# A change to a kernel

A Trainium2 kernel in raw Bass. Each change is traced through the code before it is run; then its result is given, and at the end why.

## The inputs

From the reference program:

~~~python
kernel_name = 'mk_gps_d1_gnn_r32_877eb1'
~~~

The reference program's inputs, by name, type and shape:

~~~text
x: float32 [625, 768]
src: int32 [10625]
dst: int32 [10625]
L0_gnn_W1s: float32 [768, 768]
L0_gnn_b1s: float32 [768]
L0_gnn_W1d: float32 [768, 768]
L0_gnn_b1d: float32 [768]
L0_gnn_attn1: float32 [8, 96]
L0_gnn_ln1_w: float32 [768]
L0_gnn_ln1_b: float32 [768]
L0_gnn_Wos: float32 [768, 768]
L0_gnn_bos: float32 [768]
L0_gnn_Wod: float32 [768, 768]
L0_gnn_bod: float32 [768]
L0_gnn_attno: float32 [1, 768]
L0_gnn_lno_w: float32 [768]
L0_gnn_lno_b: float32 [768]
L0_mix_qkv_w: float32 [2304, 768]
L0_mix_qkv_b: float32 [2304]
L0_mix_proj_w: float32 [768, 768]
L0_mix_proj_b: float32 [768]
L0_mix_proj_mat: float32 [256, 64]
L0_ffn_gate_weight: float32 [8, 768]
L0_ffn_gate_bias: float32 [8]
L0_ffn_w1: float32 [8, 512, 768]
L0_ffn_w2: float32 [8, 768, 512]
L0_ffn_w3: float32 [8, 512, 768]
L0_ffn_sw1: float32 [512, 768]
L0_ffn_sw2: float32 [768, 512]
L0_ffn_sw3: float32 [512, 768]
~~~

## The kernel

This version passes the check below. Parts that the changes do not touch are left out, as marked.

~~~python
from contextlib import ExitStack
import concourse.bass as bass
from concourse import mybir
ACT = mybir.ActivationFunctionType
ALU = mybir.AluOpType
AX = mybir.AxisListType
F32 = mybir.dt.float32
F32R = mybir.dt.float32r
F16 = mybir.dt.float16
I32 = mybir.dt.int32
N = 625
P = 125
T = N // P
D = 768
KC = D // 128
HALF = D // 2
TP = 626
EDGES = 10625
EP = 128
ET = -(-EDGES // EP)
FULL = EDGES // EP
LAST_ROWS = -(-(EDGES - EP * FULL) // 16) * 16 or EP
SPREAD = 12
G = 5
W = 6
# ... lines 26 to 31 stand in the diff
Z_HEADS = 5
DX = D + HEADS1
MH = 12
MD = 64
MF = 256
EXPERTS = 9
ROUTED = EXPERTS - 1
CAP = 128
DE_SLOTS = 8
PROJ_STEPS = 5 + 2 * T
PROJ_FROM = 66
TREE = N // 2
BL = CAP // 128
JOBS_MIN = -(-2 * N // CAP) // 2 * 2
JOBS = -(-((2 * N + ROUTED * (CAP - 1)) // CAP) // 2) * 2
NB = (JOBS + 2) * BL
INTER = 512
IC = INTER // 128
LN_EPS = 1e-5
NEG = -1.0e30
BIG = 1.0e30
PIECE = 1536
def build(nc, x, src, dst, W1s, b1s, W1d, b1d, attn1, ln1_w, ln1_b, Wos, bos, Wod, bod, attno, lno_w,
          lno_b, qkv_wT, qk_bcols, v_brow, proj_wT, proj_b, proj_matT, gate_wT, gate_bias, moe_w, out):
    ctx = ExitStack()
    with ctx:
        def sem(name):
            return ctx.enter_context(nc.semaphore(name))
        def sb(name, shape, dt, stack=ctx):
            return stack.enter_context(nc.sbuf_tensor(name, shape, dt))
        def zone(tensors):
            with ExitStack() as here:
                return [sb(name, shape, dt, here) for name, shape, dt in tensors]
        def dram(name, shape, dt=F32):
            return nc.dram_tensor(name, shape, dt, kind="Internal").ap()
        WL = [DX, D + 1]
        table_src = [dram(f"table_src{l}", (N, WL[l])) for l in range(2)]
        table_dst = [dram(f"table_dst{l}", (N + 1, WL[l])) for l in range(2)]
        HL = [HEADS1, 1]
        dense_logits = [dram(f"dense_logits{l}", (CELLS, HL[l])) for l in range(2)]
        xf_rows = dram("xf_rows", (N, D))
        y_rows = dram("y_rows", (2 * N + 128, D))
        ident = sb("ident", [128, 128], F32)
        iota_i = sb("iota_i", [128, TP], I32)
        iota_h = sb("iota_h", [128, TP], F16)
# ... lines 77 to 92 left out
        den = sb("den", [P, T, HEADS1], F32)
        rden = sb("rden", [P, T, HEADS1], F32)
        mix_rden = sb("mix_rden", [P, T, MH], F32)
        qk_bias = sb("qk_bias", [128, 2 * KC], F32)
        cw = sb("cw", [P, T, EXPERTS], F32)
        gate_s = sb("gate_s", [P, T, 8], F32)
        gate_k = sb("gate_k", [P, T, 8], F32)
        gate_r = sb("gate_r", [P, T, 8], F32)
        gate_t = sb("gate_t", [P, T, 8], F32)
        gate_g = sb("gate_g", [P, T, 4], F32)
        gate_b = sb("gate_b", [P, 8], F32)
        gate_w_raw = sb("gate_w_raw", [128, KC, 8], F32)
        gate_w_hi = sb("gate_w_hi", [128, KC, 8], F32R)
        gate_w_lo = sb("gate_w_lo", [128, KC, 8], F32R)
        ones_row = sb("ones_row", [1, P], F32)
        token_i = sb("token_i", [P, T, 2, 2], I32)
        token_f = sb("token_f", [P, T, 2, 2], F32)
        empty_i = sb("empty_i", [128, 1], I32)
        empty_f = sb("empty_f", [128, 1], F32)
        choice = sb("choice", [P, 3, T, 2], F32)
        block_hot = sb("block_hot", [P, 2 * T, NB], F32)
        empty_row = sb("empty_row", [128, NB], F32)
        place = sb("place", [P, T, 8], F32)
        step_f = sb("step_f", [P, T, 8], F32)
        routed = sb("routed", [P, T, 8], F32)
        numbers = sb("numbers", [P, 128], F32)
        job_count = sb("job_count", [P, 8], F32)
        job_end = sb("job_end", [P, 9], F32)
        job_cmp = sb("job_cmp", [P, JOBS + 1, 8], F32)
        job_expert_f = sb("job_expert_f", [P, JOBS + 1], F32)
        job_expert = sb("job_expert", [P, JOBS + 1], I32)
        jobs_i = sb("jobs_i", [P, 2], I32)
        blocks_f = sb("blocks_f", [P, T, 8], F32)
        list_block = sb("list_block", [P, T, 8], F32)
        before = sb("before", [P, T + 1, 8], F32)
        lower = sb("lower", [P, P], F32)
        ones = sb("ones", [P, P], F32)
        lst = sb("lst", [128, NB, 4], I32)
        gather_i = sb("gather_i", [128, BL], I32)
        scatter_i = sb("scatter_i", [128, BL], I32)
        counts, rows = zone([("counts", [P, T, N], F32), ("rows", [128, 4, D], F32)])
        (hid,) = zone([("hid", [128, 2, IC, TP], F32R)])
# ... lines 135 to 140 stand in the diff
        xt = sb("xt", [128, T * D], F32)
        xt_v = xt[:, 0:KC * N].rearrange("p (k n) -> p k n", k=KC)
        x2 = xt[0:P, :].rearrange("p (t d) -> p t d", t=T)
        (at,) = zone([("at", [128, 2, KC, TP], F32R)])
        mix_qt, mix_kt, mix_v, mix_kp, mix_kv = zone([
            ("mix_qt", [128, 2, N], F32), ("mix_kt", [128, 2, N], F32), ("mix_v", [P, 2, T, 2, MD + 1], F32),
            ("mix_kp", [P, 2, T, MF], F32), ("mix_kv", [128, 2, 2, MD + 1], F32)])
        de, dl_b, dl_a, dl_c, _, dpt1, tree, elu_o_t, elu_m_t = zone([
            ("de", [P, DE_SLOTS, N], F32), ("dl_b", [128, N * 8], F32), ("dl_a", [128, N * 8], F32), ("dl_c", [128, N * 8], F32),
            ("under_raw", [P, 2 * KC * TP + 4 * KC * HALF + 2 * KC * HALF - DE_SLOTS * N - 3 * N * 8], F32), ("dpt", [P, 4 * N], F32),
            ("tree", [P, TREE * 8], F32), ("elu_o", [P, D], F32), ("elu_m", [P, D], F32)])
        dl1_all = (dl_a, dl_b, dl_c)
        dl1 = tuple(v[0:P, :] for v in dl1_all)
        (atg,) = zone([("atg", [128, 2, KC, CAP], F32R)])
        sb("zone_a", [128, 2 * KC * TP], F32)
        wp0, wp1, wraw0, wraw1, fd_stage = zone([
            ("wp0", [128, 2, KC, HALF], F32R), ("wp1", [128, 2, KC, HALF], F32R),
            ("wraw0", [128, KC, HALF], F32), ("wraw1", [128, KC, HALF], F32), ("fd_stage", [P, T, DX], F32)])
        ring_s, ring_d, hot_s, hot_d = zone([
            ("ring_s", [EP, G, DX], F32), ("ring_d", [EP, G, DX], F32),
            ("hot_s", [EP, G, TP], F16), ("hot_d", [EP, G, TP], F16)])
        _, mix_w, pmt, v_row, mix_qp, mix_out = zone([
            ("under_ring", [P, 2 * G * DX], F32), ("mix_w", [128, 2, KC, 3 * 128], F32),
            ("pmt", [128, MF], F32), ("v_row", [1, D], F32), ("mix_qp", [128, 2, 2, N], F32),
            ("mix_out", [P, T, MH, MD + 1], F32)])
        _, wp8, wraw9, wp9 = zone([
            ("under_ring2", [P, 2 * G * DX], F32), ("wp8", [128, 2, KC, HALF], F32R),
            ("wraw9", [128, KC, HALF], F32), ("wp9", [128, 2, KC, HALF], F32R)])
        _, neg = zone([
            ("under_neg", [P, 6 * KC * HALF + T * DX], F32), ("neg", [128, NEG_W], F32)])
        dl2_all, dpt2, elu_o2, elu_m2 = zone([
            ("dl2", [128, T, N], F32), ("dpt2", [P, 4 * N], F32), ("elu_o2", [P, D], F32), ("elu_m2", [P, D], F32)])
        _, gnn, _, xf = zone([
            ("under_gnn", [P, 2 * G * DX], F32), ("gnn", [P, T, D], F32),
            ("under_xf", [P, 6 * 6 * INTER - 2 * G * DX - 2 * T * D], F32), ("xf", [P, T, D], F32)])
        (we,) = zone([("we", [128, 6, 6 * INTER], F32R)])
        _, eraw, silu = zone([("under_we", [128, 6 * 6 * INTER], F32), ("eraw", [128, 3, PIECE], F32),
                              ("silu", [128, 2, TP], F32)])
        (y_in_all,) = zone([("y_in", [128, T, 2, D], F32)])
        dl2, y_in = dl2_all[0:P], y_in_all[0:P]
        raws = [eraw[:, 0, :], eraw[:, 1, :], eraw[:, 2, :], raw3[:, :], raw4[:, :], raw5[:, :]]
        sb("zone_c", [128, 6 * 6 * INTER + 3 * PIECE + 2 * TP - T * D], F32)
        (wraw8,) = zone([("wraw8", [128, KC, HALF], F32)])
        wp, wraw = [wp0, wp1] * 4 + [wp8, wp9], [wraw0, wraw1] * 4 + [wraw8, wraw9]
        b1_all = sb("b1", [128, T, D], F32)
        b1 = b1_all[0:P]
        ps = ctx.enter_context(nc.psum_tensor("ps", [128, 8, 512], F32))
        x_loaded = [sem(f"x_loaded{t}") for t in range(T)]
        idx_loaded, const_ready, pads_ready = sem("idx_loaded"), sem("const_ready"), sem("pads_ready")
        edge_f_ready, edge_tr_full, idx_ready = sem("edge_f_ready"), sem("edge_tr_full"), sem("idx_ready")
        mix_ones = sem("mix_ones")
        small_loaded = sem("small_loaded")
        rows_loaded = {name: sem("rows_" + name) for name in ("gat1", "ln1", "attn2", "gat2s", "gat2d", "ln2", "proj")}
        ln_var, ln_std, ln_done = sem("ln_var"), sem("ln_std"), sem("ln_done")
        tr_full, tr_hi, tr_lo = sem("tr_full"), sem("tr_hi"), sem("tr_lo")
        raw_loaded = [sem(f"raw_loaded{i}") for i in range(2)]
        w_hi, w_lo = sem("w_hi"), sem("w_lo")
        mm_full, mm_used = sem("mm_full"), sem("mm_used")
        src_written = [sem(f"src_written{l}") for l in range(2)]
        dst_written = [sem(f"dst_written{l}") for l in range(2)]
        pool_turn = sem("pool_turn")
        pool_const = sem("pool_const")
        neg_ready, filled = sem("neg_ready"), [sem(f"filled{l}") for l in range(2)]
        gathered = [sem(f"gathered{j}") for j in range(G)]
        ext_ready, att_scaled = sem("ext_ready"), sem("att_scaled")
        z_ready, mul_ready = [sem(f"z_ready{l}") for l in range(2)], [sem(f"mul_ready{l}") for l in range(2)]
        bias_joined, x_biased = sem("bias_joined"), sem("x_biased")
        z_moved, z2_moved = sem("z_moved"), sem("z2_moved")
        edge_done = [sem(f"edge_done{l}") for l in range(2)]
        scattered = [sem(f"scattered{w}") for w in range(W)]
        hot_square, hot_d_ready = sem("hot_square"), sem("hot_d_ready")
        hot_ready, hot_used, counts_ready = sem("hot_ready"), sem("hot_used"), sem("counts_ready")
        dl_loaded = [[sem(f"dl_loaded{l}_{i}") for i in range((3, T)[l])] for l in range(2)]
        max_ready = [sem(f"max_ready{l}") for l in range(2)]
        exp_ready = [sem(f"exp_ready{l}") for l in range(2)]
        probs_ready = [sem(f"probs_ready{l}") for l in range(2)]
        pt_full = [sem(f"pt_full{l}") for l in range(2)]
        pt_copied = [sem(f"pt_copied{l}") for l in range(2)]
        agg_full = [sem(f"agg_full{l}") for l in range(2)]
        elu_min = [sem(f"elu_min{l}") for l in range(2)]
        elu_max = [sem(f"elu_max{l}") for l in range(2)]
        elu_exp = [sem(f"elu_exp{l}") for l in range(2)]
        out_ready = [sem(f"out_ready{l}") for l in range(2)]
        mixc_loaded = sem("mixc_loaded")
        mixw_loaded = [sem(f"mixw_loaded{i}") for i in range(2)]
        mix_full, mix_used = sem("mix_full"), sem("mix_used")
# ... lines 227 to 232 stand in the diff
        dispatch_const, xf_stored = sem("dispatch_const"), sem("xf_stored")
        routed_ready, place_full, place_read = sem("routed_ready"), sem("place_full"), sem("place_read")
        jobs_ready, entries_ready, list_full, list_ready = (sem(n) for n in ("jobs_ready", "entries_ready", "list_full", "list_ready"))
        landed = sem("landed")
        gather_i_ready, scatter_i_ready = sem("gather_i_ready"), sem("scatter_i_ready")
        xg_loaded, ht_full = sem("xg_loaded"), sem("ht_full")
        tg_full, tg_hi, tg_lo, w1_used = sem("tg_full"), sem("tg_hi"), sem("tg_lo"), sem("w1_used")
        y_loaded = [sem(f"y_loaded{t}") for t in range(T)]
        sum_done = sem("sum_done")
        up_hi, up_lo, w2_hi, w2_lo = (sem(n) for n in ("up_hi", "up_lo", "w2_hi", "w2_lo"))
        up_full, silu_done, hid_f, hid_hi, hid_lo = (sem(n) for n in
            ("up_full", "silu_done", "hid_f", "hid_hi", "hid_lo"))
        down_full, down_used = sem("down_full"), sem("down_used")
        out_stored = sem("out_stored")
        step = sem("step")
        astep = sem("astep")
        def pt_psum(u):
            return ps[0:P, 2 * (u % 2):2 * (u % 2) + 2, :].rearrange("p a b -> p (a b)")[:, 512 - 4 * P:512 + P]
        z_ps = ps[:, 7, 0:Z_HEADS * DH1]
        z2_ps = ps[:, 6:8, :].rearrange("p a b -> p (a b)")[:, 0:D]
        def tr_psum(n, t):
            if n == 0:
                b = 2 * ((t + 2) % 4)
            elif n == 1:
                b = 6
            else:
                b = 2 * (t % 2) if n == 3 else 4
            return (ps[:, b:b + 2, :].rearrange("p a b -> p (a b)")[:, 512 - 4 * P:512 + 2 * P]
                    .rearrange("p (k n) -> p k n", k=KC))
        def first(g):
            return isinstance(g, int) and g == 0
        def jobs(eng, start, body, finish):
            start()
            for g in range(2):
                body(g)
            with eng.Fori(1, JOBS_MIN // 2) as m:
                for parity in range(2):
                    body(2 * m + parity)
            eng.wait_ge(jobs_ready, 1)
            count = eng.value_load(jobs_i[0:1, 0:1], min_val=JOBS_MIN, max_val=JOBS)
            with eng.Fori(JOBS_MIN // 2, JOBS // 2) as m:
# ... lines 274 to 287 left out
        cell_rows = [[dense_logits[l][t * P * N:(t * P + 128) * N, :].rearrange("(p s) h -> p (s h)", p=128) for t in range(T)]
# ... lines 289 to 303 left out
        def _(sp):
# ... lines 305 to 330 left out
            def store_table(l, n):
                table, rows_of, written = ((table_src[l], fs, src_written[l]), (table_dst[l], fd_stage, dst_written[l]))[n]
                for t in range(T):
# ... lines 334 to 337 left out
                    if n == 1 and t == 0:
                        sp.dma_start(table[N:N + 1, :], rows_of[0:1, 0, 0:WL[l]]).then_inc(written, 16)
# ... lines 340 to 398 left out
            def store_xf():
                for t in range(T):
                    sp.wait_ge(ln_done, 2 * T + t + 1)
                    for a, b in PARTS:
                        sp.dma_start(xf_rows[t * P + a:t * P + b, :], xf[a:b, t, :]).then_inc(xf_stored, 16)
            sp.wait_ge(mm_used, 50)
            for q in range(6):
# ... lines 406 to 409 left out
                if q >= 4:
                    sp.wait_ge(up_lo, q - 3)
                load_piece(ROUTED, q, q % 4)
            def load_pieces(g, qs):
                at_job = slice(g, g + 1) if isinstance(g, int) else bass.ds(g, 1)
                e = sp.value_load(job_expert[0:1, at_job], min_val=0, max_val=ROUTED)
                for q in qs:
# ... lines 417 to 419 left out
                    elif not first(g):
                        sp.wait_ge(up_lo, 4 * g + q + 1)
                    elif q < 2:
                        sp.wait_ge(w2_lo, q + 1)
                    else:
                        sp.wait_ge(up_lo, q + 1)
# ... lines 426 to 450 left out
        def _(pool):
            pool.memset(ident[:, :], 0.0).then_inc(const_ready, 1)
            pool.wait_ge(const_ready, 1)
            pool.affine_select(out=ident[:, :], in_=ident[:, :], compare_op=ALU.not_equal, fill=1.0, base=0,
                               pattern=[[-1, 128]], channel_multiplier=1).then_inc(const_ready, 1)
            pool.iota(iota_i[:, :], pattern=[[1, TP]], base=0, channel_multiplier=0).then_inc(const_ready, 1)
            pool.memset(eps_ln[:, :], LN_EPS).then_inc(const_ready, 1)
            pool.iota(edge_i[:, 0, :], pattern=[[1, EP]], base=0, channel_multiplier=0)
            pool.iota(edge_i[:, 1, :], pattern=[[0, EP]], base=N, channel_multiplier=0).then_inc(pads_ready, 1)
# ... lines 460 to 463 left out
            pool.iota(empty_i[:, :], pattern=[[0, 1]], base=2 * N + 1, channel_multiplier=1)
# ... lines 465 to 540 left out
        def _(act):
# ... lines 542 to 549 left out
            def transposed_hi(n, t):
                cols = slice(t * P, (t + 1) * P)
                act.wait_ge(tr_full, n * T + t + 1)
                if n == 0:
                    act.copy(xt_v[:, :, cols], tr_psum(n, t))
                act.copy(at[:, 0, :, cols], tr_psum(n, t)).then_inc(tr_hi, 1)
            def weights_hi(qs):
                for q in qs:
# ... lines 558 to 560 left out
                    act.copy(wp[q][:, 0, :, :], wraw[q][:, :, :]).then_inc(w_hi, 1)
# ... lines 562 to 583 left out
            def rows_of_dst(t):
# ... lines 585 to 589 left out
                act.copy(z_ps, ring_d[:, t % G, 0:Z_HEADS * DH1]).then_inc(z_moved, 1)
# ... lines 591 to 596 left out
            for c in range(T):
                act.copy(counts[:, c, 0:512], ps[0:P, c, :])
                b, o = (5, c * 113) if c < 4 else (6, 0)
                last = act.copy(counts[:, c, 512:N], ps[0:P, b, o:o + 113])
            last.then_inc(counts_ready, 1)
            def dense(l):
                H = HL[l]
                pt = dpt1 if l == 0 else dpt2
                def exps(u):
# ... lines 606 to 614 left out
                    act.activation(o, i, ACT.Exp, bias=mxv[:, c, h:h + 1]).then_inc(exp_ready[l], 1)
                def copy_probs(v):
# ... lines 617 to 620 left out
                    act.copy(pt[:, m * N:(m + 1) * N], pt_psum(v)).then_inc(pt_copied[l], 1)
                if l == 1:
# ... lines 623 to 626 left out
                    for c in range(T + 1):
                        if c < T:
# ... lines 629 to 632 left out
                            act.activation(elu_m2[:, :], elu_m2[:, :], ACT.Exp).then_inc(elu_exp[l], 1)
# ... lines 634 to 642 left out
                for u in range(H * T + OUT_LAG + 2):
# ... lines 644 to 652 left out
                    if rest == 0 and 1 <= c <= T:
                        act.wait_ge(elu_min[l], c)
                        act.activation(elu_m_t[:, :], elu_m_t[:, :], ACT.Exp).then_inc(elu_exp[l], 1)
# ... lines 656 to 668 left out
                return act.activation(o, o, ACT.Copy, bias=1e-3)
            for n, (kind, r, h, i) in enumerate(MIX_STEPS):
                act.wait_ge(mix_full, n + 1)
                b, m = mix_bank(n), r % 2
                if (kind, r, h, i) == ("qp", 0, 0, 0):
                    act.wait_ge(dst_written[1], TABLE + 16)
                    act.wait_ge(filled[1], 16)
                if kind in ("q", "k"):
                    which, dstt = (0, mix_qt) if kind == "q" else (1, mix_kt)
                    c0, c1 = MIX_COLS[i]
                    last = act.activation(dstt[:, m, c0:c1], ps[:, b, 0:c1 - c0], ACT.Identity,
                                          bias=qk_bias[:, which * KC + r:which * KC + r + 1])
                elif kind == "v":
                    t0, t1 = (0, 4) if i == 0 else (4, T)
                    last = act.copy(mix_v[:, m, t0:t1, :, 0:MD],
                                    ps[0:P, b, 0:(t1 - t0) * 128].rearrange("p (t h d) -> p t h d", h=2, d=MD))
                elif kind == "kp":
                    t0, t1 = 2 * i, min(2 * i + 2, T)
                    last = features(mix_kp[:, h, t0:t1, :], ps[0:P, b, 0:(t1 - t0) * MF].rearrange("p (t m) -> p t m", m=MF))
                elif kind == "qp":
                    c0, c1 = MIX_COLS[i % 2]
                    last = features(mix_qp[:, h, i // 2, c0:c1], ps[:, b, 0:c1 - c0])
                elif kind == "kv":
                    last = act.copy(mix_kv[:, h, :, :], ps[:, b, 0:2 * (MD + 1)].rearrange("p (m d) -> p m d", m=2))
                else:
                    last = act.copy(mix_out[:, :, 2 * r + h, :], ps[0:P, b, NUM_AT:NUM_AT + T * (MD + 1)].rearrange("p (t d) -> p t d", t=T))
                last.then_inc(mix_used, 1)
                if (kind, r, h) == ("num", KC - 1, 0):
                    weights_hi([8])
            for t in range(T):
                transposed_hi(2, t)
            act.wait_ge(mixo_done, T)
            weights_hi([9])
            act.wait_ge(small_loaded, 48)
            act.copy(gate_w_hi[:, :, :], gate_w_raw[:, :, :]).then_inc(gw_hi, 1)
            def split_hi(g, qs):
                for q in qs:
                    if g is None:
                        act.wait_ge(eraw_loaded[q % 4], 16 * (q // 4 + 1))
                    else:
                        act.wait_ge(eraw_loaded[q], 16 * g + 16 * (3, 3, 2, 2, 1, 1)[q])
                    src = raws[q % 4 if g is None else q]
# ... lines 711 to 722 stand in the diff
            for j in range(IC):
                a = 4 * (j % 2)
                act.wait_ge(up_full, j + 1)
                if j >= 2:
                    act.wait_ge(hid_lo, j - 1)
                act.activation(silu[:, j % 2, 0:314], ps[:, a, 0:314], ACT.Silu)
                act.activation(silu[:, j % 2, 314:TP], ps[:, a + 1, 0:312], ACT.Silu).then_inc(silu_done, 1)
                act.wait_ge(hid_f, j + 1)
                act.copy(hid[:, 0, j, :], silu[:, j % 2, :]).then_inc(hid_hi, 1)
            def tokens_hi(g):
                act.wait_ge(tg_full, g + 1)
                act.copy(atg[:, 0, :, :], tg_psum()).then_inc(tg_hi, 1)
            def hidden_hi(g):
                act.wait_ge(ht_full, g + 1)
                act.wait_ge(down_full, 2 * g + 10)
                act.copy(hid_t[:, 0, :, :], ps[:, HT_BANK, :].rearrange("p (j n) -> p j n", j=IC)).then_inc(hid_hi, 1)
            def start():
                act.wait_ge(up_full, IC)
                split_hi(0, range(4))
                tokens_hi(0)
            def body(g):
                if not first(g):
                    hidden_hi(g - 1)
                act.wait_ge(w1_used, g + 1)
                split_hi(g + 1, (0, 1))
                act.wait_ge(up_full, g + IC + 1)
                act.wait_ge(hid_f, g + IC)
                act.activation(silu[:, 0, 0:INTER], ps[:, 0, :], ACT.Silu).then_inc(silu_done, 1)
                tokens_hi(g + 1)
                split_hi(g + 1, (2, 3))
                act.wait_ge(down_full, 2 * g + 10)
                split_hi(g, (4, 5))
            def finish(last):
                hidden_hi(last)
            jobs(act, start, body, finish)
        @block.vector
        def _(dve):
            ticks = [0]
            def after(ins):
                ticks[0] += 1
                ins.then_inc(step, 1)
# ... lines 764 to 779 left out
            def transposed_lo(n, t):
                cols = slice(t * P, (t + 1) * P)
                dve.wait_ge(tr_hi, n * T + t + 1)
                dve.tensor_tensor(at[:, 1, :, cols], tr_psum(n, t), at[:, 0, :, cols].bitcast(F32), ALU.subtract).then_inc(tr_lo, 1)
# ... lines 784 to 835 left out
            dve.scalar_tensor_tensor(out=cell_i[:, :], in0=dst_f[:, :], scalar=float(N), in1=src_f[:, :],
# ... lines 837 to 962 left out
            def dense(l):
# ... lines 964 to 978 left out
                def joined(c):
                    w = TREE * 8 // 8
                    after(dve.tensor_copy(tree[:, w:w + 8], dl1[c % 3][:, 2 * TREE * 8:N * 8]))
# ... lines 982 to 1052 left out
            def second():
                dve.wait_ge(mm_used, 50)
                dve.memset(at[:, :, :, N:TP].bitcast(F32), 0.0)
# ... lines 1056 to 1058 left out
                for c in range(T + 1):
# ... lines 1060 to 1068 left out
                                                       op0=ALU.subtract, op1=ALU.mult))
                        after(dve.scalar_tensor_tensor(out=x2[:, c - 1, :], in0=o, scalar=rstd[:, c - 1:c], in1=x2[:, c - 1, :],
                                                       op0=ALU.mult, op1=ALU.add))
                        ln_stats(c - 1, x2[:, c - 1, :])
                    if c >= 3:
                        transposed_lo(3, c - 3)
                    if c < T:
                        dve.wait_ge(elu_exp[1], c + 1)
                        dve.wait_ge(elu_max[1], c + 1)
                        dve.scalar_tensor_tensor(out=gnn[:, c, :], in0=elu_m2[:, :], scalar=-1.0, in1=elu_o2[:, :],
                                                 op0=ALU.add, op1=ALU.add).then_inc(out_ready[1], 1)
                        dve.wait_ge(out_ready[1], c + 1)
                        ln_stats(c, gnn[:, c, :])
                    if c >= 1:
                        ln_rstd(3, c - 1)
                        normalise(c - 1, x2[:, c - 1, :], xf[:, c - 1, :]).then_inc(ln_done, 1)
            dve.wait_ge(counts_ready, 1)
            dense(0)
            for t in range(2, T):
                transposed_lo(1, t)
            weights_lo([5])
            dve.wait_ge(rows_loaded["attn2"], 16)
            products_out(4, fs, 3, "gat2s", attention=True)
            weights_lo([6])
            products_out(5, fs, 3, "gat2s", attention=True)
            weights_lo([7])
            products_out(6, fd_stage, 1, "gat2d", attention=True)
            products_out(7, fd_stage, 1, "gat2d", attention=True)
            dve.memset(mix_v[:, :, :, :, MD:MD + 1], 1.0).then_inc(mix_ones, 1)
            edges_second()
            dve.wait_ge(rows_loaded["ln2"], 32)
            dve.wait_ge(gw_hi, 1)
            dve.tensor_tensor(gate_w_lo[:, :, :], gate_w_raw[:, :, :], gate_w_hi[:, :, :].bitcast(F32), ALU.subtract).then_inc(gw_lo, 1)
            dense(1)
            def split_lo(g, qs):
                for q in qs:
                    if q < 4:
                        dve.wait_ge(up_hi, q + 1 if g is None else 4 * g + q + 5)
                    else:
                        dve.wait_ge(w2_hi, q - 3 if g is None else 2 * g + q - 1)
                    src = raws[q % 4 if g is None else q]
                    m, h = q // 2, q % 2
# ... lines 1111 to 1119 stand in the diff
            dve.wait_ge(gate_exp, 1)
            after(dve.tensor_scalar(gate_s[:, :, :], gate_s[:, :, :], 1.0, None, ALU.add))
            after(dve.reciprocal(gate_s[:, :, :], gate_s[:, :, :]))
            after(dve.tensor_tensor(gate_k[:, :, :], gate_s[:, :, :], gate_b[:, :].unsqueeze(1).to_broadcast([P, T, 8]), ALU.add))
            pairs = gate_k[:, :, :].rearrange("p t (g e) -> p t g e", e=2)
            after(dve.tensor_tensor(gate_g[:, :, :], pairs[:, :, :, 0], pairs[:, :, :, 1], ALU.add))
            def ranks(score, n):
                after(dve.memset(gate_r[:, :, 0:n], 0.0))
                for i in range(n):
                    o = score[:, :, i:i + 1]
                    if i > 0:
                        dve.tensor_tensor(gate_t[:, :, 0:i], o.to_broadcast([P, T, i]), score[:, :, 0:i], ALU.is_gt)
                    if i + 1 < n:
                        dve.tensor_tensor(gate_t[:, :, i + 1:n], o.to_broadcast([P, T, n - i - 1]), score[:, :, i + 1:n], ALU.is_ge)
                    after(dve.memset(gate_t[:, :, i:i + 1], 0.0))
                    after(dve.tensor_tensor(gate_r[:, :, 0:n], gate_r[:, :, 0:n], gate_t[:, :, 0:n], ALU.add))
            ranks(gate_g, 4)
            after(dve.tensor_scalar(gate_t[:, :, 0:4], gate_r[:, :, 0:4], 2.0, -BIG, ALU.is_ge, ALU.mult))
            gt2 = gate_t[:, :, 0:4].unsqueeze(3).to_broadcast([P, T, 4, 2])
            after(dve.tensor_tensor(pairs, pairs, gt2, ALU.add))
            ranks(gate_k, 8)
            after(dve.tensor_scalar(gate_t[:, :, :], gate_r[:, :, :], 2.0, None, ALU.is_lt))
            after(dve.tensor_tensor(gate_s[:, :, :], gate_s[:, :, :], gate_t[:, :, :], ALU.mult))
            after(dve.tensor_reduce(gate_g[:, :, 0:1].rearrange("p t a -> p (t a)"), gate_s[:, :, :], AX.X, ALU.add))
            after(dve.tensor_scalar(gate_g[:, :, 0:1], gate_g[:, :, 0:1], 1e-6, None, ALU.add))
            after(dve.reciprocal(gate_g[:, :, 0:1], gate_g[:, :, 0:1]))
            after(dve.tensor_tensor(cw[:, :, 0:8], gate_s[:, :, :], gate_g[:, :, 0:1].to_broadcast([P, T, 8]), ALU.mult))
            dve.tensor_scalar(routed[:, :, :], gate_r[:, :, :], 2.0, None, ALU.is_lt).then_inc(routed_ready, 1)
            def entry(j, values, o):
                after(dve.tensor_scalar(step_f[:, :, :], gate_r[:, :, :], float(j), None, ALU.is_equal))
                after(dve.tensor_tensor(step_f[:, :, :], step_f[:, :, :], values, ALU.mult))
                after(dve.tensor_reduce(o, step_f[:, :, :], AX.X, ALU.add))
            for j in range(2):
                entry(j, cw[:, :, 0:8], choice[:, 2, :, j])
            after(dve.memset(before[:, 0, :], 0.0))
            def places():
                dve.wait_ge(place_full, 1)
                dve.tensor_copy(place[:, :, :], ps[0:P, 3, 320:360].rearrange("p (t e) -> p t e", t=T))
                dve.tensor_copy(step_f[:, :, :], ps[0:P, 3, 360:400].rearrange("p (t e) -> p t e", t=T)).then_inc(place_read, 1)
                dve.wait_ge(place_read, 1)
                for t in range(T):
                    after(dve.tensor_tensor(before[:, t + 1, :], before[:, t, :], step_f[:, t, :], ALU.add))
                after(dve.tensor_scalar(job_count[:, :], before[:, T, :], 0.0, None, ALU.is_gt))
                for m in range(CAP, N, CAP):
# ... lines 1164 to 1177 left out
                for m in range(256, N, 128):
# ... lines 1179 to 1204 left out
            split_lo(None, (4, 5))
            for j in range(IC):
# ... lines 1207 to 1209 left out
                dve.tensor_tensor(silu[:, j % 2, 314:TP], silu[:, j % 2, 314:TP], ps[:, a + 1, 0:312], ALU.mult).then_inc(hid_f, 1)
# ... lines 1211 to 1217 left out
            for u in range(10):
                if u in (0, 4):
                    split_lo(0, (0, 1) if u == 0 else (2, 3))
# ... lines 1221 to 1240 left out
            def body(g):
                if not first(g):
                    hidden_lo(g - 1)
                split_lo(g + 1, (0, 1))
# ... lines 1245 to 1249 left out
                split_lo(g + 1, (2, 3))
                if not first(g):
                    weighted(g - 1)
                split_lo(g, (4, 5))
# ... lines 1254 to 1264 left out
        def _(pe):
            def mm3(o, lt, r, start, stop):
                pe.matmul(o, lt(0), r(0), start=start, stop=False)
                pe.matmul(o, lt(0), r(1), start=False, stop=False)
                return pe.matmul(o, lt(1), r(0), start=False, stop=stop)
            def transposes(n, t, src):
                if n == 2:
                    pe.wait_ge(mixo_done, t + 1)
                else:
                    pe.wait_ge(ln_done, (n - (n == 3)) * T + t + 1)
                back = (4, 1, 1, 2)[n]
                if t >= back:
                    pe.wait_ge(tr_lo, n * T + t - back + 1)
                elif n == 1:
                    pe.wait_ge(elu_min[0], 4)
                elif n == 3:
                    pe.wait_ge(pt_copied[1], T)
                for k in range(KC):
                    last = pe.transpose(tr_psum(n, t)[:, k, :], src[:, t, k * 128:(k + 1) * 128], ident[0:P, 0:P])
                last.then_inc(tr_full, 1)
            def products(q, n, tiles=range(T)):
                pe.wait_ge(w_lo, q + 1)
                for t in tiles:
                    pe.wait_ge(tr_lo, n * T + t + 1)
# ... lines 1289 to 1291 left out
                    for k in range(KC):
                        last = mm3(ps[0:P, u % 4, 0:HALF],
                                   lambda s: at[:, s, k, t * P:(t + 1) * P],
# ... lines 1295 to 1299 left out
            pe.wait_ge(tr_lo, 4)
            products(0, 0)
            pe.wait_ge(edge_f_ready, 1)
            pe.wait_ge(tr_lo, T)
            for n in range(2):
                last = pe.transpose(ps[:, 4 + n, 0:ET], edge_f[:, n, :], ident[0:ET, 0:ET])
# ... lines 1306 to 1310 left out
            cbanks = [(c, 0, 0, 512) for c in range(T)] + [(5 if c < 4 else 6, c * 113 if c < 4 else 0, 512, N) for c in range(T)]
# ... lines 1312 to 1321 left out
            def dense(l):
# ... lines 1323 to 1325 left out
                for u in range(H * T + AGG_LAG):
                    if u < H * T:
# ... lines 1328 to 1332 left out
                        for s in range(T):
                            last = pe.transpose(pt_psum(u)[:, s * P:(s + 1) * P], e[:, s * P:(s + 1) * P], ident[0:P, 0:P])
# ... lines 1335 to 1338 left out
                    if v >= 0:
# ... lines 1340 to 1344 left out
                        for part in range(1 if H > 1 else 2):
# ... lines 1346 to 1348 left out
                            for s in range(T):
                                last = pe.matmul(o, pt[:, m * N + s * P:m * N + (s + 1) * P], fs[:, s, col:col + w],
                                                 start=s == 0, stop=s == T - 1)
                        last.then_inc(agg_full[l], 1)
                        if l == 1 and c >= 2:
                            transposes(3, c - 2, xf)
# ... lines 1355 to 1377 left out
                        pe.wait_ge(mixw_loaded[m], 48 * (r // 2 + 1))
                    s = 0 if kind == "q" else 1
                    c0, c1 = MIX_COLS[i]
                    for k in range(KC):
                        last = pe.matmul(ps[:, b, 0:c1 - c0], mix_w[:, 1 - m, k, s * 128:(s + 1) * 128], xt_v[:, k, c0:c1],
                                         start=k == 0, stop=k == KC - 1)
                elif kind == "v":
                    for x_, t in enumerate(range(4) if i == 0 else range(4, T)):
                        o = ps[0:P, b, x_ * 128:(x_ + 1) * 128]
                        pe.matmul(o, ones_row[:, :], v_row[:, r * 128:(r + 1) * 128], start=True, stop=False)
                        for k in range(KC):
                            last = pe.matmul(o, xt_v[:, k, t * P:(t + 1) * P], mix_w[:, 1 - m, k, 256:384], start=False, stop=k == KC - 1)
                elif kind == "kp":
                    emptied("k", r, 0)
                    for t in range(2 * i, min(2 * i + 2, T)):
                        last = pe.matmul(ps[0:P, b, (t % 2) * MF:(t % 2 + 1) * MF], mix_kt[hp, m, t * P:(t + 1) * P],
                                         pmt[hp, :], start=True, stop=True)
                elif kind == "qp":
                    emptied("q", r, 0)
                    c0, c1 = MIX_COLS[i % 2]
                    last = pe.matmul(ps[:, b, 0:c1 - c0], pmt[hp, (i // 2) * 128:(i // 2 + 1) * 128], mix_qt[hp, m, c0:c1],
                                     start=True, stop=True)
                elif kind == "kv":
                    emptied("v", r, 0)
                    emptied("kp", r, h)
                    for f in range(2):
                        for t in range(T):
                            last = pe.matmul(ps[:, b, f * (MD + 1):(f + 1) * (MD + 1)], mix_kp[:, h, t, f * 128:(f + 1) * 128],
                                             mix_v[:, m, t, h, :], start=t == 0, stop=t == T - 1)
                else:
                    emptied("qp", r, h)
                    emptied("kv", r, h)
                    for t in range(T):
                        for f in range(2):
                            last = pe.matmul(ps[0:P, b, NUM_AT + t * (MD + 1):NUM_AT + (t + 1) * (MD + 1)], mix_qp[:, h, f, t * P:(t + 1) * P],
                                             mix_kv[:, h, f, :], start=f == 0, stop=f == 1)
                last.then_inc(mix_full, 1)
            transposes(2, 0, b1)
            for t in range(T):
                if t + 1 < T:
                    transposes(2, t + 1, b1)
                products(8, 2, (t,))
# ... lines 1420 to 1448 stand in the diff
                            pe.wait_ge(place_read, 1)
                        for k in range(KC):
                            last = mm3(ps[:, bank, 0:b_ - a], lambda s: w13[m][s][:, k, j * 128:(j + 1) * 128],
                                       lambda s: at[:, s, k, a:b_], k == 0, k == KC - 1)
                last.then_inc(up_full, 1)
                if j == 1:
                    pe.wait_ge(hid_f, 1)
                    pe.wait_ge(dispatch_const, 2)
                    pe.wait_ge(routed_ready, 1)
                    rt = routed[:, :, :].rearrange("p t e -> p (t e)")
                    pe.matmul(ps[0:P, 3, 320:360], lower[:, :], rt, start=True, stop=True)
                    pe.matmul(ps[0:P, 3, 360:400], ones[:, :], rt, start=True, stop=True).then_inc(place_full, 1)
            pe.wait_ge(w2_lo, 2)
            pe.wait_ge(hid_f, IC - 1)
            pe.wait_ge(entries_ready, 1)
            for n in range(2 * T):
                last = pe.matmul(ps[:, 3, 400:400 + 3 * NB], slot_hot[:, n, :], entries[:, n, :, :].rearrange("p b c -> p (b c)"),
                                 start=n == 0, stop=n == 2 * T - 1)
            last.then_inc(list_full, 1)
            for us in (range(4), range(4, 8), range(8, 10)):
                for k in range(IC):
                    if us[0] == 0:
                        pe.wait_ge(hid_lo, k + 1)
                    for u in us:
                        t, h = u // 2, u % 2
                        if u == 3 and k == 0:
                            pe.wait_ge(list_ready, 1)
                        if u >= 8 and k == 0:
                            pe.wait_ge(down_used, down_bank(u) + 1)
                        last = mm3(ps[0:P, down_bank(u), 0:HALF], lambda s: hid[:, s, k, t * P:(t + 1) * P],
                                   lambda s: w2v[s][:, k, h * HALF:(h + 1) * HALF], k == 0, k == IC - 1)
                        if k == IC - 1:
                            last.then_inc(down_full, 1)
            def transpose_tokens(g):
                pe.wait_ge(xg_loaded, 16 * g + 16)
                if not first(g):
                    pe.wait_ge(tg_lo, g)
                for k in range(KC):
                    last = pe.transpose(tg_psum()[:, k, :], xg[:, k * 128:(k + 1) * 128], ident[:, :])
                last.then_inc(tg_full, 1)
            def up(m):
                for k in range(KC):
                    last = mm3(ps[:, m, :], lambda s: atg[:, s, k, :], lambda s: w13[m][s][:, k, :], k == 0, k == KC - 1)
                return last
            def transpose_hidden(g):
                pe.wait_ge(hid_f, g + IC + 1)
                for j in range(IC):
                    last = pe.transpose(ps[:, HT_BANK, j * 128:(j + 1) * 128], hid_rows[:, j * 128:(j + 1) * 128], ident[:, :])
                last.then_inc(ht_full, 1)
            def down(g):
# ... lines 1499 to 1501 left out
                for h in range(2):
                    for k in range(IC):
                        last = mm3(ps[:, DOWN_BANKS[h], 0:HALF], lambda s: hid_t[:, s, k, :],
# ... lines 1505 to 1509 left out
            def body(g):
                pe.wait_ge(up_lo, 4 * g + 6)
# ... lines 1512 to 1516 left out
                pe.wait_ge(up_lo, 4 * g + 8)
# ... lines 1518 to 1535 left out
MIX_STEPS = mixer_steps()
MIX_COLS = ((0, 313), (313, N))
# ... lines 1538 to 1540 left out
def mix_bank(n):
    kind, _, h, _ = MIX_STEPS[n]
# ... lines 1543 to 1548 left out
def lay_out(inputs):
# ... lines 1550 to 1563 left out
    def pieces(w, chunks):
        e, o, i = w.shape
        t = w.transpose(0, 2, 1).reshape(e, 2, chunks // 2, 128, o)
        return t.transpose(0, 1, 3, 2, 4).reshape(e, 2, 128, PIECE)
# ... lines 1568 to 1571 left out
def kernel(**inputs):
# ... lines 1573 to 1583 left out
    args['out'] = nc.dram_tensor("out_0_dram", (N, D), _mybir.dt.from_np(_np.dtype('float32')), kind="ExternalOutput").ap()
# ... lines 1585 to 1587 left out
~~~

## The check

Each version is built for the chip and then run in the instruction-level simulator with its race detector on. The run must end, and the outputs must be finite and agree with the reference within bounds. A version can fail by a data race, a semaphore race, a deadlock, NaN or inf, wrong values, a read of memory that it has not written, or a refusal by the build. The simulator fills memory that was never written with NaN and refuses most reads of bytes that still belong to an earlier tile. The race detector takes semaphore waits and drains, with what follows from them, as order. Queue order serves between TensorE's matmuls and transposes, except in the row-tile case below; on another engine it does not order a compute instruction's write after an earlier compute instruction's read, whatever the distance. It also counts as data races, when nothing orders them, two engines on one PSUM bank and 32-partition quadrant, reads included; two matmuls from different row tiles of one tiling mode into one bank and quadrant; and two Pool instructions in which different Q7 cores both read or both write the same 16 partitions, the cores being counted from each operand's start partition. A wait on an engine's compute instruction covers its earlier compute instructions. Most reads of SBUF or PSUM bytes last written under another tensor's name are refused, padding included.

## Change 1, to the kernel above

~~~diff
--- before.py
+++ after.py
@@ -26,6 +26,7 @@
 CELLS = 128 * 3072
 NEG_W = 1024
 PARTS = ((0, 112), (112, 125))
+GATE_COLS = ((0, 2 * P), (2 * P, N + 1))
 ROW_PARTS = (((0, 128),),) * 4 + (PARTS,)
 HEADS1 = 8
 DH1 = D // HEADS1
@@ -135,6 +136,7 @@
         hid_t, hid_rows, raw4, raw5, y_sb = zone([("hid_t", [128, 2, IC, CAP], F32R), ("hid_rows", [128, INTER], F32),
                                                    ("raw4", [128, PIECE], F32), ("raw5", [128, PIECE], F32), ("y_sb", [128, D], F32)])
         sb("zone_d", [128, T * N + 4 * D], F32)
+        _, gate_rows = zone([("under_gate", [128, PIECE], F32), ("gate_rows", [8, TP], F32)])
         raw3, xg = zone([("raw3", [128, PIECE], F32), ("xg", [128, D], F32)])
         _, slot_hot, entries = zone([("under_hot", [128, PIECE], F32), ("slot_hot", [P, 2 * T, 128], F32), ("entries", [P, 2 * T, NB, 3], F32)])
         fs = sb("fs", [P, T, DX], F32)
@@ -227,6 +229,7 @@
         mixr_done = sem("mixr_done")
         mixo_done = sem("mixo_done")
         xagain_loaded = sem("xagain_loaded")
+        gate_part, gate_moved = sem("gate_part"), sem("gate_moved")
         gate_full, gate_exp, gate_done = sem("gate_full"), sem("gate_exp"), sem("gate_done")
         gw_hi, gw_lo = sem("gw_hi"), sem("gw_lo")
         eraw_loaded = [sem(f"eraw_loaded{i}") for i in range(6)]
@@ -711,12 +714,16 @@
                     m, h = q // 2, q % 2
                     act.copy(we[:, 2 * m, h * PIECE:(h + 1) * PIECE], src).then_inc(up_hi if q < 4 else w2_hi, 1)
             dense(1)
+            act.wait_ge(gate_part, 1)
+            act.copy(gate_rows[:, 0:2 * P], ps[0:8, 6, 0:2 * P]).then_inc(gate_moved, 1)
             split_hi(None, (0, 1))
             transposed_hi(3, 3)
             transposed_hi(3, 4)
             split_hi(None, (2, 3))
+            act.wait_ge(gate_part, 2)
+            act.copy(gate_rows[:, 2 * P:TP], ps[0:8, 7, 0:3 * P + 1]).then_inc(gate_moved, 1)
             act.wait_ge(gate_full, 1)
-            act.activation(gate_s[:, :, :], ps[0:P, 7, 0:T * 8].rearrange("p (t e) -> p t e", t=T), ACT.Exp,
+            act.activation(gate_s[:, :, :], ps[0:P, 6, 384:384 + T * 8].rearrange("p (t e) -> p t e", t=T), ACT.Exp,
                            scale=-1.0).then_inc(gate_exp, 1)
             act.wait_ge(xf_stored, 16 * len(PARTS) * T)
             split_hi(None, (4, 5))
@@ -1111,9 +1118,9 @@
                     part = slice(h * PIECE, (h + 1) * PIECE)
                     dve.tensor_tensor(we[:, 2 * m + 1, part], src, we[:, 2 * m, part].bitcast(F32),
                                       ALU.subtract).then_inc(up_lo if q < 4 else w2_lo, 1)
-            split_lo(None, (0, 1))
             transposed_lo(3, 3)
             transposed_lo(3, 4)
+            split_lo(None, (0, 1))
             split_lo(None, (2, 3))
             def cmp(o, a, b, op):
                 after(dve.tensor_tensor(o, a, b, op))
@@ -1420,29 +1427,36 @@
             products(9, 2)
             pe.wait_ge(mm_used, 50)
             dense(1)
-            def gate_product(t):
-                pe.wait_ge(tr_lo, 3 * T + t + 1)
+            def gate_product(n):
+                a, b_ = GATE_COLS[n]
+                pe.wait_ge(tr_lo, 3 * T + (2, T)[n])
                 for k in range(KC):
-                    last = mm3(ps[0:P, 7, t * 8:(t + 1) * 8], lambda s: at[:, s, k, t * P:(t + 1) * P],
-                               lambda s: (gate_w_hi, gate_w_lo)[s][:, k, :], k == 0, k == KC - 1)
-                return last
-            transposes(3, 3, xf)
+                    last = mm3(ps[0:8, 6 + n, 0:b_ - a], lambda s: (gate_w_hi, gate_w_lo)[s][:, k, :],
+                               lambda s: at[:, s, k, a:b_], k == 0, k == KC - 1)
+                last.then_inc(gate_part, 1)
+            def gate_columns():
+                for t in range(T):
+                    pe.wait_ge(gate_moved, 1 if t < 2 else 2)
+                    last = pe.transpose(ps[0:P, 6, 384 + t * 8:392 + t * 8], gate_rows[:, t * P:(t + 1) * P], ident[0:8, 0:8])
+                last.then_inc(gate_full, 1)
             pe.wait_ge(gw_lo, 1)
             pe.wait_ge(elu_max[1], 4)
-            for t in range(3):
-                gate_product(t)
+            gate_product(0)
+            transposes(3, 3, xf)
             transposes(3, 4, xf)
-            gate_product(3)
-            gate_product(4).then_inc(gate_full, 1)
+            gate_product(1)
             w13 = [[we[:, 2 * m + s, :].rearrange("p (k i) -> p k i", i=INTER) for s in range(2)] for m in range(2)]
             w2v = [we[:, 4 + s, :].rearrange("p (k d) -> p k d", d=D) for s in range(2)]
-            pe.wait_ge(up_lo, 4)
             for j in range(IC):
                 if j == 1:
                     pe.wait_ge(gate_exp, 1)
                 if j >= 2:
                     pe.wait_ge(hid_f, j - 1)
                 for m in range(2):
+                    if j == 0:
+                        pe.wait_ge(up_lo, 2 * m + 2)
+                        if m == 1:
+                            gate_columns()
                     for n, (a, b_) in enumerate(((0, 314), (314, TP))):
                         bank = 4 * (j % 2) + 2 * m + n
                         if j == 2 and bank == 3:
~~~

### Trace

1. The diff, in order.
 - `GATE_COLS = ((0, 250), (250, 626))`.
 - `gate_rows` [8, 626] F32 sits at words 1536..2161 after `zone_d`. It overlaps `fs`, `xg` (1536..2303) and `slot_hot` (1536..2815), but not `raw3` (0..1535).
 - New semaphores `gate_part` and `gate_moved`.
 - ScalarE gains two copies, from bank 6 cols 0:250 and bank 7 cols 0:376. The Exp now reads bank 6 cols 384:424.
 - VectorE does `transposed_lo(3,3)` and `(3,4)` before `split_lo(None,(0,1))`.
 - TensorE computes the gate as 8 output rows in two parts, transposes back, and replaces the `up_lo` 4 wait by `2 * m + 2` inside j=0.

2. Shapes. Part 0 has stationary `gate_w_*[:, k, :]` [128, 8] and moving `at[:, s, k, 0:250]`, giving ps[0:8, 6, 0:250]. Part 1 moves 376 columns into ps[0:8, 7, 0:376]. Both stay within 512 columns of one bank. The copy target `2 * P:TP` is 376 wide and the source `0:3 * P + 1` is 376. The products are hi·hi, hi·lo and lo·hi, the same three terms with operands swapped. F32R feeds both sides as before.

3. Is at column 625 written? `dve.memset(at[:, :, :, N:TP]...)` opens `second()`, ahead of every tr_lo for n=3, so the wait tr_lo 20 covers it. The up products already read up to TP.

4. Back-transposes. The input `gate_rows[:, t*125:(t+1)*125]` is [8, 125] F32, with identity `ident[0:8, 0:8]`. The output ps[0:125, 6, 384+8t:392+8t] is F32 and fits the bank (last column 423). Tiles 0 and 1 use columns 0..249, the first copy, under gate_moved 1. Tiles 2..4 use 250..624, under gate_moved 2. The Exp view `(t e)` matches 8t+e. The start bits each transpose clears do no harm, because nothing accumulates in bank 6 then; the Trainium skill states that clearing touches bits, not data.

5. Does the first `gate_product(0)` write to bank 6 meet a dense(1) reader? Before, `transposes(3,3)` with ln_done 14 stood in front of the gate products; it has moved behind. The remaining waits are tr_lo 17, gw_lo 1 and elu_max[1] 4. In VectorE's loop tr_lo 17 is `transposed_lo(3, 1)` at c=4. The c=3 trip before it ended with `wait_ge(elu_exp[1], 4)` and `elu_max[1]` 4. So the min and max work for c=3 is finished, whichever engine holds each. The aggregate bank formula is in lines left out. The old bank 7 writes had no wait on c=4's readers, so c=4 does not hold bank 7; a two-bank output alternating 4-5 and 6-7 fits, and then bank 6 is free too. The bank pair remains the one unseen point.

6. Deadlock around that move? tr_lo 17 needs tr_full 17, issued inside TensorE's dense loop at c=3, and tr_hi 17 from ScalarE's dense loop. Neither needs gate_part. ScalarE then waits gate_part 1, which TensorE gives before `transposes(3,3)`. That transpose needs ln_done 14 and tr_lo 17; `transposes(3,4)` needs ln_done 15 and tr_lo 18. All come from VectorE's `second()` loop, whose last trip needs only ScalarE's dense work. No cycle here.

7. The tail. ScalarE does split_hi(0,1), hi(3,3), hi(3,4), split_hi(2,3), then waits gate_part 2. VectorE does lo(3,3), lo(3,4), giving tr_lo 20, then the splits. TensorE runs `gate_product(1)` at tr_lo 20, giving gate_part 2. It then waits up_lo 2 (m=0) and up_lo 4 (m=1), then gate_moved 2, gives gate_full and waits gate_exp. up_lo 4 needs up_hi 4, already issued by ScalarE before its gate_part 2 wait. SP's q=4 load waits up_lo 1, which is only later now; nothing before it on VectorE needs that load. The chain runs through.

8. Banks in j=0. m=0 writes banks 0 and 1, last used by `tr_psum(3,4)`. m=1 writes banks 2 and 3, last used by `tr_psum(3,3)`. Could VectorE still be reading there? up_lo 2 is incremented after both transposed_lo instructions on VectorE, and each of those waited for ScalarE's hi copy. The reordering on VectorE makes the earlier up_lo 2 wait safe. The operands of m=0 are we[:, 0] and we[:, 1], pieces q=0 and 1, complete at up_lo 2. m=1 needs q=2 and 3, complete at 4.

9. Banks 6 and 7. ScalarE's bank 6 copy ends before any back-transpose (`gate_moved` 1). While it runs, TensorE writes banks 0-3 and 7 only. The bank 7 copy follows gate_part 2; TensorE meanwhile writes 0, 1, then, from gate_columns, bank 6. Banks 4..7 are written again at j=1 behind `gate_exp` 1, which follows both copies and the Exp on ScalarE.

10. `gate_rows` memory. Can its first write hit live `fs`? The last TensorE reads of `fs` are the dense(1) aggregates. gate_part 1 comes after them on TensorE, where matmuls complete in program order by the Trainium skill. The table stores that read `fs` precede the edge gathers and the dense loads that lead there. All 626 columns are written under the name, columns 0..624 before the transposes that read them. `slot_hot` depends on the gate ranks, behind `dve.wait_ge(gate_exp, 1)`, though its writing lines are left out; `xg` is gathered after the list exists. TensorE's reads of gate_rows end before gate_full.

11. Overlap of `we` with dense buffers. `we[:, 0]` covers most of dl2 and is now written after gate_part 1, later than before. `we[:, 1]` covers dpt2 and part of elu_o2; VectorE writes it after tr_lo 20, again later. `we[:, 2]` and `[:, 3]` cover gnn and elu_m2 and keep their place after tile 4's normalise. xf (words 14592 on) is overwritten by q=4,5 behind gate_full and xf_stored, as before.

12. Semaphores. gate_part has one producer and one waiter, gate_moved likewise; thresholds 1 and 2 follow issue order on one engine. gate_full still rises once. Two more names are taken of the 256 on the core, of which some are reserved. ScalarE may read PSUM partitions 0:8 and write SBUF; TensorE reads SBUF and writes PSUM.

13. Weighing. No fault follows from the printed lines. The riskiest new access is the bank 6 write of `gate_product(0)` ahead of the old ln_done wait; `pe.wait_ge(tr_lo, 3 * T + (2, T)[n])` with `elu_max[1]` 4 closes it, apart from the unseen bank formula. Values should be those of the old gate. Forecast: the version passes.

Verdict before the run: it passes the check (chance of passing: 86 in 100).

### Result

The version passed the check. It also gave the right result on a Trainium2 chip.

## Why change 1 passed

A near version failed with a data race:

~~~text
PsumBankConflict: PSUM bank conflict (core 0): PE WRITE(ps) and the earlier Activation READ(ps) both use PSUM bank 7, partitions 0-31, and nothing orders them: the earlier instruction is Activation instruction #659 and engine PE is only synchronized with Activation instructions through #658.
Prior Instruction I-4127 : ACT TensorCopy wait:S[gate_part]>=2 out=[dt.float32@gate_rows_set+250:[[626, 8], [1, 376]]] in=[dt.float32@ps_set+3584:[[4096, 8], [1, 376]]]  update:S[gate_moved]++1
[cut]
~~~

From that version to this one:

~~~diff
--- before.py
+++ after.py
@@ -724,5 +724,5 @@
             act.copy(gate_rows[:, 2 * P:TP], ps[0:8, 7, 0:3 * P + 1]).then_inc(gate_moved, 1)
             act.wait_ge(gate_full, 1)
-            act.activation(gate_s[:, :, :], ps[0:P, 7, 384:384 + T * 8].rearrange("p (t e) -> p t e", t=T), ACT.Exp,
+            act.activation(gate_s[:, :, :], ps[0:P, 6, 384:384 + T * 8].rearrange("p (t e) -> p t e", t=T), ACT.Exp,
                            scale=-1.0).then_inc(gate_exp, 1)
             act.wait_ge(xf_stored, 16 * len(PARTS) * T)
@@ -1119,7 +1119,7 @@
                     dve.tensor_tensor(we[:, 2 * m + 1, part], src, we[:, 2 * m, part].bitcast(F32),
                                       ALU.subtract).then_inc(up_lo if q < 4 else w2_lo, 1)
-            split_lo(None, (0, 1))
             transposed_lo(3, 3)
             transposed_lo(3, 4)
+            split_lo(None, (0, 1))
             split_lo(None, (2, 3))
             def cmp(o, a, b, op):
@@ -1438,5 +1438,5 @@
                 for t in range(T):
                     pe.wait_ge(gate_moved, 1 if t < 2 else 2)
-                    last = pe.transpose(ps[0:P, 7, 384 + t * 8:392 + t * 8], gate_rows[:, t * P:(t + 1) * P], ident[0:8, 0:8])
+                    last = pe.transpose(ps[0:P, 6, 384 + t * 8:392 + t * 8], gate_rows[:, t * P:(t + 1) * P], ident[0:8, 0:8])
                 last.then_inc(gate_full, 1)
             pe.wait_ge(gw_lo, 1)
~~~

The easiest break is TensorE's back-transposes running beside ScalarE's second copy. For `t < 2` TensorE passes `pe.wait_ge(gate_moved, 1 if t < 2 else 2)` at value 1, while the copy `ps[0:8, 7, 0:3 * P + 1]` may still be reading bank 7. This version sends all five transposes to `ps[0:P, 6, 384 + t * 8:392 + t * 8]`. The only ScalarE read of bank 6 between `gate_product(0)` and them is the first copy, and `gate_moved` 1 covers it. Bank 7 is next written at j = 1, behind `gate_exp` 1.

The near version had the same columns 384 on in bank 7. The message names the ScalarE read as #659, the copy waiting on `gate_part` 2, and says TensorE is synchronized only through #658, the ScalarE instruction before it: likely the q = 3 copy of `split_hi`, which TensorE's wait for `up_lo` 4 covers. The `gate_moved` 1 copy stands earlier still in ScalarE's order. The TensorE write is likely the transpose of t = 0. Columns 384 on and 0:376 are disjoint, but the deciding rule goes by bank and 32-partition quadrant. The message applies it, and the Trainium skill's PSUM page states it for the chip too: disjoint columns still collide. The near version on a chip: not run.

The trace in hindsight. The forecast was right. Step 9 decided it: during the bank 7 copy TensorE writes only banks 0, 1 and 6.

Step 5 is false: "The old bank 7 writes had no wait on c=4's readers". They followed `transposes(3, 3, xf)`, which waits `ln_done` 14; VectorE gives that at c = 4, after waiting `elu_max[1]` 5.

Step 8 is false: "The reordering on VectorE makes the earlier up_lo 2 wait safe". `gate_product(1)` had already made TensorE wait for `tr_lo` 20 before j = 0.

Step 5's freedom of bank 6 was a guess from the left-out aggregate banks; the pass settles it for the checker. Step 10 leaned on left-out stores and `slot_hot` writes, which raised no complaint.

To carry over. When a PSUM evacuation is split in parts and TensorE resumes after the first part, check that its next writes avoid every bank and quadrant that a later part still reads, even at disjoint columns.
